# A change to a kernel

A Trainium2 kernel in raw Bass. Each change is traced through the code before it is run; then its result is given, and at the end why.

## The inputs

The reference program's inputs, by name, type and shape:

~~~text
x: float32 [1, 128, 128]
ctx_1024: float32 [1, 2048, 128]
mask_Bx1x1xS2_if1: int32 [1, 1, 1, 2048]
L0_xattn_w_sim: float32 [384]
L0_xattn_b_sim: float32 [1]
L0_xattn_W_qv: float32 [512, 128]
L0_xattn_b_qv: float32 [128]
L0_attn_Wq: float32 [128, 128]
L0_attn_bq: float32 [128]
L0_attn_Wk: float32 [128, 128]
L0_attn_bk: float32 [128]
L0_attn_Wv: float32 [128, 128]
L0_attn_bv: float32 [128]
L0_attn_Wo: float32 [128, 128]
L0_attn_bo: float32 [128]
L0_ffn_q_w: float32 [128, 128]
L0_ffn_q_b: float32 [128]
L0_ffn_k_w: float32 [128, 64]
L0_ffn_k_b: float32 [64]
L0_ffn_v_w: float32 [128, 64]
L0_ffn_v_b: float32 [64]
L0_ffn_o_w: float32 [128, 128]
L0_ffn_o_b: float32 [128]
L0_ffn_router_w: float32 [128, 8]
L0_ffn_router_b: float32 [8]
L0_ffn_w1: float32 [8, 128, 256]
L0_ffn_b1: float32 [8, 256]
L0_ffn_w2: float32 [8, 256, 128]
L0_ffn_b2: float32 [8, 128]
L1_xattn_Wq: float32 [128, 128]
L1_xattn_bq: float32 [128]
L1_xattn_Wk: float32 [128, 128]
L1_xattn_bk: float32 [128]
L1_xattn_Wv: float32 [128, 128]
L1_xattn_bv: float32 [128]
L1_xattn_Wo: float32 [128, 128]
L1_xattn_bo: float32 [128]
L1_attn_qkv_weight: float32 [384, 128]
L1_attn_proj_weight: float32 [128, 128]
L1_attn_proj_bias: float32 [128]
L1_ffn_q_nw: float32 [255, 128]
L1_ffn_q_nb: float32 [255]
L1_ffn_q_w1: float32 [256, 128, 16]
L1_ffn_q_b1: float32 [256, 16]
L1_ffn_q_w2: float32 [256, 16, 128]
L1_ffn_q_b2: float32 [256, 128]
L1_ffn_k_nw: float32 [255, 128]
L1_ffn_k_nb: float32 [255]
L1_ffn_k_w1: float32 [256, 128, 16]
L1_ffn_k_b1: float32 [256, 16]
L1_ffn_k_w2: float32 [256, 16, 128]
L1_ffn_k_b2: float32 [256, 128]
L1_ffn_v_nw: float32 [255, 128]
L1_ffn_v_nb: float32 [255]
L1_ffn_v_w1: float32 [256, 128, 16]
L1_ffn_v_b1: float32 [256, 16]
L1_ffn_v_w2: float32 [256, 16, 128]
L1_ffn_v_b2: float32 [256, 128]
L1_ffn_f_nw: float32 [255, 128]
L1_ffn_f_nb: float32 [255]
L1_ffn_f_w1: float32 [256, 128, 16]
L1_ffn_f_b1: float32 [256, 16]
L1_ffn_f_w2: float32 [256, 16, 128]
L1_ffn_f_b2: float32 [256, 128]
L2_xattn_W_q: float32 [128, 128]
L2_xattn_W_k: float32 [128, 128]
L2_xattn_W_v: float32 [128, 128]
L2_xattn_W_o: float32 [128, 128]
L2_xattn_b_o: float32 [128]
L2_attn_Wqkv: float32 [384, 128]
L2_attn_Wout: float32 [128, 128]
L2_attn_Wpos: float32 [16, 4]
L2_attn_coeffs: float32 [4, 101]
L2_ffn_ln1_scale: float32 [128]
L2_ffn_ln1_bias: float32 [128]
L2_ffn_w_qkv: float32 [128, 384]
L2_ffn_b_qkv: float32 [384]
L2_ffn_w_attnproj: float32 [128, 128]
L2_ffn_b_attnproj: float32 [128]
L2_ffn_ln2_scale: float32 [128]
L2_ffn_ln2_bias: float32 [128]
L2_ffn_w_gate: float32 [128, 8]
L2_ffn_b_gate: float32 [8]
L2_ffn_w_fc: float32 [8, 128, 512]
L2_ffn_b_fc: float32 [8, 512]
L2_ffn_w_fcproj: float32 [8, 512, 128]
L2_ffn_b_fcproj: float32 [8, 128]
L3_xattn_w_kv: float32 [128, 2048]
L3_xattn_w_q: float32 [128, 1024]
L3_xattn_w_out1: float32 [1024, 128]
L3_xattn_w_out2: float32 [128, 128]
L3_xattn_gamma: float32 [128]
L3_attn_Wq: float32 [128, 128]
L3_attn_Wk: float32 [128, 128]
L3_attn_Wv: float32 [128, 128]
L3_attn_Wm1: float32 [32, 128]
L3_attn_bm1: float32 [32]
L3_attn_Wm2: float32 [16, 32]
L3_attn_bm2: float32 [16]
L3_attn_Wproj: float32 [128, 128]
L3_attn_Wfc: float32 [512, 128]
L3_attn_Wcp: float32 [128, 512]
L3_ffn_conf_w: float32 [8, 128]
L3_ffn_conf_b: float32 [8]
L3_ffn_gate_w: float32 [8, 512, 128]
L3_ffn_up_w: float32 [8, 512, 128]
L3_ffn_down_w: float32 [8, 128, 512]
L3_ffn_wealth: float32 [8]
~~~

## The kernel

This version passes the check below. Parts that the changes do not touch are left out, as marked.

~~~python
from contextlib import ExitStack
import numpy as np
import concourse.bass as bass
from concourse import mybir
F32 = mybir.dt.float32
BF16 = mybir.dt.bfloat16
F32R = mybir.dt.float32r
I32 = mybir.dt.int32
ALU = mybir.AluOpType
ACT = mybir.ActivationFunctionType
AX = mybir.AxisListType
P = 128
CTX = 2048
KT_N = CTX // P
BANK = 512
NB = CTX // BANK
# ... lines 17 to 20 left out
DEPTH = 8
LW = 16
LEAF1 = LW * P + LW
HALF1 = LEAF1 // 2
CHAIN = 9
# ... lines 26 to 31 stand in the diff
QUADS = H // 4
UNITS = KT_N
SHOWN = 105
LEAD = 14
HELD = 16
# ... lines 37 to 65 left out
PACKS = {"first": FIRST, "const": CONST, "cols": COLS, "w_a": W_A, "w_l0f": W_L0F, "w_b": W_B, "w_c": W_C,
# ... lines 67 to 70 left out
class Steps:
    def __init__(self, sem):
        self.sem, self.order, self.value, self.taken = sem, [], {}, 0
    def plan(self, *names):
        for n in names:
            assert n not in self.value, n
            self.order.append(n)
            self.value[n] = len(self.order)
    def at(self, name):
        return self.value[name]
    def now(self, name):
        assert self.order[self.taken] == name, (self.order[self.taken], name)
        self.taken += 1
        return 1
def build(nc, dram, out, scratch):
    ctx = ExitStack()
    with ctx:
        def sb(name, shape, dt=F32):
            return ctx.enter_context(nc.sbuf_tensor(name, shape, dt))
        def sem(name):
            return ctx.enter_context(nc.semaphore(name))
        ps = ctx.enter_context(nc.psum_tensor("banks", [P, 8, BANK], F32))
        tiles = {n: sb("p_" + n, [P, width(PACKS[n])]) for n in ("first", "const", "cols", "w_a")}
        rows_t = sb("p_rows", [P, width(ROWS)])
        REG = 8192
        region_at = -(-nc.sbuf_base // 32) * 32
        region = sb("region", [P, 3 * REG])
        ctxT = sb("ctxT", [P, CTX])
        keysT = sb("keysT", [P, CTX])
# ... lines 100 to 105 stand in the diff
        xs = sb("xs", [P, 2, P])
        xb = sb("xb", [P, P])
        xn = sb("xn", [P, P])
        xnT = sb("xnT", [P, P])
        tA = sb("tA", [P, P])
# ... lines 111 to 142 left out
        quad_rows = sb("quad_rows", [P, 240])
        quad_sums = sb("quad_sums", [P, 240])
        own = sb("own", [P, 2])
        peaks = sb("peaks", [P, 2, 8])
# ... lines 147 to 152 stand in the diff
        at = {}
        for n, pack in (*((n, PACKS[n]) for n in tiles), ("rows", ROWS)):
            base = rows_t if n == "rows" else tiles[n]
            o = 0
# ... lines 157 to 165 left out
        spare = probs[:, :, :].rearrange("p a b -> p (a b)")
        weighed = region[:, 0:HELD * BANK]
# ... lines 168 to 177 left out
        sbq_at = -(-nc.sbuf_base // 32) * 32
        sbq = sb("sbq", [P, CTX])
        def over(name, shape, offset):
            return nc.alloc_sbuf_tensor_at(name, shape, F32R, offset=offset)
# ... lines 182 to 187 stand in the diff
        rows_hi = over("rows_hi", [P, CTX], probsT_at)
        rows_lo = over("rows_lo", [P, CTX], values_at)
        weights_hi = over("weights_hi", [P, KT_N, 2, P], region_at)
        weights_lo = over("weights_lo", [P, KT_N, 2, P], region_at + 4 * 2 * CTX)
        w_vo = region[:, 2 * REG + 3 * CTX:3 * REG]
        b2rows = sbq[:, 8 * P:]
        ident = at["ident"]
        T, V, A, G = (Steps(sem(n)) for n in ("tensor_steps", "vector_steps", "scalar_steps", "gpsimd_steps"))
# ... lines 196 to 201 stand in the diff
                  *("leaf1_" + t for t in "qkvf"), *("leaf0_" + t for t in "qkvf"),
                  *("leaf2_" + t for t in "qkvf"), "w_b", "w_c", "w_l2f", "l2f_b2", "w_l3f", "w_l3d", "ctx2", "bias", "keys_l1x", "keys_l2x", "rows_l2x")}
        load_n = {}
        stored = sem("stored")
# ... lines 206 to 211 left out
        def al(act, ins):
            linked["a"] += 1
            ins.then_inc(a_link, 1)
            act.wait_ge(a_link, linked["a"])
# ... lines 216 to 225 left out
        def mm(o, lhsT, rhs, start=True, stop=True):
            return nc.tensor.matmul(o, lhsT, rhs, start=start, stop=stop)
# ... lines 228 to 232 left out
        def stack_keys(sp, tag, high):
            low = G if tag == "l2x" else V
            sp.wait_ge(low.sem, low.at((tag, "low", 3)))
            for t in range(4):
                for part in range(3):
                    src = (high if part < 2 else keysT[:, :])[32 * t:32 * t + 32, :]
# ... lines 239 to 241 left out
            if tag == "l2x":
                load("rows_l2x", keys_r["l2x"][96:SHOWN, :, :].bitcast(F32), keys_r["l1x"][96:SHOWN, :, :].bitcast(F32))
# ... lines 244 to 246 left out
        def loaded(eng, name):
            eng.wait_ge(loads[name], {"node": 64, "keys_l1x": 15 * 16, "keys_l2x": 12 * 16}.get(name, 16))
        @on("sp")
        def _(sp):
            load("x", xs[:, 0, :], dram["x"])
            load("first", tiles["first"][:, :], dram["first"])
# ... lines 253 to 258 left out
            load("const", tiles["const"][:, :], dram["const"])
# ... lines 260 to 271 left out
            sp.wait_ge(G.sem, G.at("const"))
# ... lines 273 to 288 left out
        def keep(n, bank):
            for _ in range(n):
                mm(ps[:, bank, 0:P], identb[:, :], identb[:, :])
# ... lines 292 to 309 left out
        def turn_tensor(pe, tag, src, ready, bank=7, n=P):
            pe.wait_ge(V.sem, V.at(ready))
            tr(ps[0:n, bank, 0:P], src, P).then_inc(T.sem, T.now(tag + ".turned"))
        def turn_vector(dve, tag, dst, bank=7, n=P):
# ... lines 314 to 329 left out
        SCALAR_TURNS = 2
# ... lines 331 to 358 left out
        def evacuated(eng, tag, g, c):
            steps = A if c < SCALAR_TURNS else V
            eng.wait_ge(steps.sem, steps.at((tag, "e", g, c)))
        def ctx_tensor(pe, tag, nh, score, weigh_tile, fill, last=None):
# ... lines 363 to 370 left out
            def turn(g, c):
# ... lines 372 to 375 left out
                for j in range(4):
                    m = tr(ps[:, 5 + c % 2, j * P:(j + 1) * P], probs[:, g % 2, (4 * c + j) * P:(4 * c + j + 1) * P])
# ... lines 378 to 411 left out
        def ctx_vector(dve, tag, nh, scale, between=None):
            def largest(h):
                for b in QUARTERS:
                    dve.wait_ge(T.sem, T.at((tag, "s", h, b)))
                    m = nc.vector.tensor_reduce(small[:, b:b + 1], ring(h, b), AX.X, ALU.max)
                vl(dve, m)
                vl(dve, nc.vector.tensor_reduce(small[:, 4:5], small[:, 0:NB], AX.X, ALU.max))
                nc.vector.tensor_scalar(nmax[:, h:h + 1], small[:, 4:5], scale, None, ALU.mult).then_inc(
# ... lines 420 to 428 left out
        def ctx_scalar(act, tag, nh, scale):
            for g in range(nh):
# ... lines 431 to 433 left out
                for b in QUARTERS:
                    nc.scalar.activation(probs[:, g % 2, b * BANK:(b + 1) * BANK], ring(g, b), ACT.Exp,
                                         bias=nmax[:, g:g + 1], scale=scale,
# ... lines 437 to 439 left out
        def sums_vector(dve, tag, nh, dst):
            dve.wait_ge(A.sem, A.at((tag, "x", nh - 1, NB - 1)))
            vl(dve, nc.vector.tensor_reduce(small3[:, 0:nh], wsum[:, :, 0:nh].rearrange("p b h -> p h b"), AX.X, ALU.add))
# ... lines 443 to 450 left out
        def taken(eng, tag, g):
            steps = A if g == 1 else V
            eng.wait_ge(steps.sem, steps.at((tag, "e", g)))
# ... lines 454 to 464 left out
        def self_tensor(pe, tag, first=None):
            pe.wait_ge(A.sem, A.at(tag + ".q"))
            pe.wait_ge(V.sem, V.at(tag + ".k"))
            for t in range(4):
                for g in range(4):
                    r = slice(32 * g, 32 * g + 8)
                    m = mm(ps[:, g, t * P:(t + 1) * P], qT4[r, t, :], kT4[r, t, :], first is None, first is None or t == 3)
# ... lines 472 to 474 left out
            for g in range(4):
                pe.wait_ge(A.sem, A.at((tag, "exp", g)))
                for j in range(4):
                    m = tr(ps[:, TURNED[g], j * P:(j + 1) * P], probs[:, 1, (4 * g + j) * P:(4 * g + j + 1) * P])
# ... lines 479 to 490 left out
            for bank, const, name in ((5, "places", ".sums"), (4, "place", ".fold")):
                for half in range(2):
                    steps = V if half else A
                    if bank == 5:
                        pe.wait_ge(steps.sem, steps.at((tag, "gathered", half)))
                    for i, g in enumerate((half, 2 + half)):
                        o = (2 * half + i) * P
                        m = mm(ps[:, bank, 0:P], at[const][:, 96 - 32 * g:224 - 32 * g], probs[:, 1, o:o + P],
# ... lines 499 to 501 left out
        def self_vector(dve, tag, scale):
            for g in range(4):
# ... lines 504 to 506 left out
                if g % 2:
                    vl(dve, nc.vector.tensor_reduce(m4, s, AX.X, ALU.max))
                    nc.vector.tensor_scalar(m4, m4, -scale, None, ALU.mult).then_inc(V.sem, V.now((tag, "sub", g)))
                    continue
                vl(dve, nc.vector.tensor_reduce(m4, s, AX.X, ALU.max))
                nc.vector.tensor_tensor(probs[:, 1, g * BANK:(g + 1) * BANK].rearrange("p (h t) -> p h t", h=4), s,
# ... lines 513 to 518 left out
            nc.vector.tensor_copy(probs[:, 1, 2 * P:4 * P], ps[:, 7, 0:2 * P]).then_inc(V.sem, V.now((tag, "gathered", 1)))
# ... lines 520 to 523 left out
        def self_scalar(act, tag, scale):
            for g in range(4):
                act.wait_ge(V.sem, V.at((tag, "sub", g)))
                p = probs[:, 1, g * BANK:(g + 1) * BANK]
                if g % 2:
                    for j in range(4):
                        h = 4 * g + j
                        m = nc.scalar.activation(probs[:, 1, h * P:(h + 1) * P], ps[:, g, j * P:(j + 1) * P], ACT.Exp,
                                                 scale=scale, bias=nmax[:, h:h + 1])
                else:
                    m = nc.scalar.activation(p, p, ACT.Exp, scale=scale)
# ... lines 535 to 538 left out
            nc.scalar.copy(probs[:, 1, 0:2 * P], ps[:, 6, 0:2 * P]).then_inc(A.sem, A.now((tag, "gathered", 0)))
        def queries_scalar(act, tag, which, scale=1.0):
            act.wait_ge(T.sem, T.at(tag + ".q"))
            if which is None:
                nc.scalar.activation(probs[:, 0, 0:BANK], ps[:, 4, :], ACT.Copy, scale=scale).then_inc(
# ... lines 544 to 550 left out
        def top2(dve, vals, mask):
# ... lines 552 to 556 left out
            vl(dve, nc.vector.tensor_tensor(small2[:, :], small2[:, :], at["before"], ALU.mult))
            vl(dve, nc.vector.tensor_tensor(small2[:, :], small2[:, :], small3[:, :], ALU.max))
            vl(dve, nc.vector.tensor_reduce(small3[:, 0:E], v3, AX.X, ALU.add))
# ... lines 560 to 575 left out
        def moe_tensor(pe, tag, w_in, w_gate, w_out, xT, per, between):
            ng = tag_groups[tag]
            def made(g, j):
                if w_gate is None:
                    pe.wait_ge(A.sem, A.at((tag, "a", g, j)))
                elif j in (0, 3):
                    pe.wait_ge(V.sem, V.at((tag, "g", g)))
            for g in range(ng + 1):
# ... lines 584 to 594 left out
                if g:
                    for j in range(4):
# ... lines 597 to 599 left out
                        m = mm(expert(tag, e),
                               probs[:, 1, (g - 1) % 2 * BANK + j * P:(g - 1) % 2 * BANK + (j + 1) * P],
                               w_out[:, c * P:(c + 1) * P], c % per == 0, c % per == per - 1)
                    m.then_inc(T.sem, T.now((tag, "o", g - 1)))
        def moe_scalar(act, tag, func, bias):
            for g in range(tag_groups[tag]):
                act.wait_ge(T.sem, T.at((tag, "h", g)))
                o = g % 2 * BANK
                if bias is None:
                    if g >= 2:
                        act.wait_ge(V.sem, V.at((tag, "g", g - 2)))
                    nc.scalar.activation(probs[:, 0, o:o + BANK], ps[:, g % 2, :], func).then_inc(
                        A.sem, A.now((tag, "a", g)))
                else:
                    if g >= 2:
                        act.wait_ge(T.sem, T.at((tag, "o", g - 2)))
                    for j in range(4):
                        nc.scalar.activation(probs[:, 1, o + j * P:o + (j + 1) * P], ps[:, g % 2, j * P:(j + 1) * P],
                                             func, bias=bias[:, 4 * g + j:4 * g + j + 1]).then_inc(
                            A.sem, A.now((tag, "a", g, j)))
        def gate_vector(dve, tag, g):
# ... lines 621 to 623 left out
            o = g % 2 * BANK
            nc.vector.tensor_tensor(probs[:, 1, o:o + BANK], probs[:, 0, o:o + BANK], ps[:, 2 + g % 2, :],
                                    ALU.mult).then_inc(V.sem, V.now((tag, "g", g)))
        G.plan("const")
        @on("pool")
        def _(pool):
            nc.gpsimd.memset(half[:, 0:1], -0.5)
            nc.gpsimd.memset(half[:, 1:2], 0.5)
            nc.gpsimd.memset(euler[:, :], float(np.e))
# ... lines 633 to 640 left out
            nc.gpsimd.memset(vaug[:, 0:H * 9], 1.0).then_inc(G.sem, G.now("const"))
# ... lines 642 to 645 left out
        def hidden_vector(dve, g):
            z = shared[96:97, :]
            vl(dve, nc.vector.tensor_reduce(seen[96:97, 0:1], z, AX.X, ALU.min))
# ... lines 649 to 658 left out
        ramped, steps = probs[0:4, 0, 0:64], probs[0:64, 0, 64:64 + H]
        def distance_tensor(pe, i):
            if i == 1:
                loaded(pe, "const")
# ... lines 663 to 667 left out
            else:
                mm(ps[0:H, 7, 128:128 + 255], steps, at["dist"][0:64, :]).then_inc(T.sem, T.now("d.3"))
        def distance_vector(dve, i):
            dve.wait_ge(T.sem, T.at(f"d.{i}"))
            o, src = ((ramped, ps[0:4, 5, 256:320]), (steps, ps[0:64, 6, 256:256 + H]),
                      (dists[:, :], ps[0:H, 7, 128:128 + 255]))[i - 1]
            nc.vector.tensor_copy(o, src).then_inc(V.sem, V.now(f"d.{i}"))
        def l0x():
# ... lines 676 to 697 left out
            def _(pe):
                oneb = one[:, :].bitcast(BF16)[:, 0:P]
                pe.wait_ge(G.sem, G.at("const"))
                for _ in range(24):
                    mm(ps[:, 6, 0:P], oneb, oneb)
                loaded(pe, "first")
# ... lines 704 to 715 left out
                ctx_tensor(pe, tag, 1, lambda h, b: mm(ring(h, b), tA[:, :], ctxT[:, b * BANK:(b + 1) * BANK]),
# ... lines 717 to 737 left out
            def _(dve):
                loaded(dve, "x")
                dve.wait_ge(G.sem, G.at("const"))
# ... lines 741 to 751 left out
                nc.vector.tensor_reduce(s[0:1, 4:5], ps[0:1, 0, 0:P], AX.X, ALU.max,
                                        negate=True).then_inc(V.sem, V.now("l0x.rowmax"))
# ... lines 754 to 773 left out
            def _(act):
                act.wait_ge(G.sem, G.at("const"))
# ... lines 776 to 783 left out
            def _(pool):
                norm_gpsimd(pool, tag)
                loaded(pool, "first")
                loaded(pool, "const")
# ... lines 788 to 827 left out
                for i, c in enumerate(("l0f_qb", "l0f_kb", "l2f_bq", "l2f_bk")):
                    heads = four_of[:, :] if i < 2 else at["hm32"]
                    m = nc.gpsimd.tensor_tensor(own_bias[:, i, :], heads, at[c].broadcast_to([P, 4]), ALU.mult)
                m.then_inc(G.sem, G.now("wide"))
        def l0a():
# ... lines 833 to 836 left out
            V.plan("d.2", ("l1x", "low", 0), "l0a.v", "mask", "l0a.q", "l0a.k", "d.3")
            T.plan(("l1x", "kp", 2))
            turn_plan("l0a.q")
            V.plan(("l1x", "low", 1))
# ... lines 841 to 843 left out
            V.plan(("l1x", "low", 2), "l0a.c", ("l1x", "low", 3))
# ... lines 845 to 848 left out
            def _(pe):
# ... lines 850 to 859 left out
                pe.wait_ge(V.sem, V.at(("l1x", "low", 0)))
# ... lines 861 to 867 left out
                pe.wait_ge(V.sem, V.at(("l1x", "low", 1)))
# ... lines 869 to 885 left out
            def _(dve):
                dve.wait_ge(V.sem, V.at("l0x.x"))
                loaded(dve, "const")
# ... lines 889 to 895 left out
                nc.vector.tensor_scalar(seen[:, 0:1], seen[:, 2:3], float(1.0 / np.sqrt(P)), None, ALU.mult)
                nc.vector.tensor_scalar(seen[:, 3:4], seen[:, 2:3], float(-1.0 / np.sqrt(P)), None,
# ... lines 898 to 1015 left out
        def route_vector(dve, tag, bias):
# ... lines 1017 to 1019 left out
            vl(dve, nc.vector.tensor_reduce(s[:, 8:9], s[:, 0:8], AX.X, ALU.max))
# ... lines 1021 to 1023 left out
            vl(dve, nc.vector.tensor_reduce(s[:, 9:10], s[:, 0:8], AX.X, ALU.add))
# ... lines 1025 to 1042 left out
        def keys_tensor(pe, tag, wk, b, bank):
            mm(ps[:, bank, :], wk, ctxT[:, b * BANK:(b + 1) * BANK]).then_inc(T.sem, T.now((tag, "kp", b)))
        def keys_scalar(act, tag, bias, b, bank, high):
            act.wait_ge(T.sem, T.at((tag, "kp", b)))
            o = high[:, b * BANK:(b + 1) * BANK].bitcast(F32R)
# ... lines 1048 to 1052 left out
        def keys_vector(dve, tag, bias, b, bank, high):
            dve.wait_ge(A.sem, A.at((tag, "k", b)))
            c = slice(b * BANK, (b + 1) * BANK)
            if bias is None:
                m = nc.vector.tensor_tensor(keysT[:, c], ps[:, bank, :], high[:, c], ALU.subtract)
            else:
                m = nc.vector.scalar_tensor_tensor(keysT[:, c], ps[:, bank, :], bias, high[:, c], ALU.add, ALU.subtract)
            m.then_inc(V.sem, V.now((tag, "low", b)))
# ... lines 1061 to 1077 left out
        def key_scalar(act, b):
            act.wait_ge(T.sem, T.at(("l2x", "kp", b)))
            c = slice(b * BANK, (b + 1) * BANK)
            nc.scalar.copy(wide_high[:, c].bitcast(F32R), ps[:, KEY_BANKS[b], :])
            nc.scalar.copy(keysT[:, c], ps[:, KEY_BANKS[b], :]).then_inc(A.sem, A.now(("l2x", "k", b)))
        def low_gpsimd(pool, b):
            pool.wait_ge(A.sem, A.at(("l2x", "k", b)))
            c = slice(b * BANK, (b + 1) * BANK)
            nc.gpsimd.tensor_tensor(keysT[:, c], keysT[:, c], wide_high[:, c], ALU.subtract).then_inc(
                G.sem, G.now(("l2x", "low", b)))
# ... lines 1088 to 1095 left out
        def cross(tag, before, w, scale, masked, q_bias, v_bias, o_bias, pack):
            G.plan(tag + ".row4")
            start_plan(tag)
            T.plan((tag, "product", 0), (tag, "product", 1))
            A.plan((tag, "high", 0), (tag, "high", 1))
            if masked:
# ... lines 1102 to 1105 left out
            V.plan((tag, "lowq", 0), (tag, "q", 0), (tag, "lowq", 1))
            if masked:
                G.plan((tag, "q", 1), ("l2x", "low", 0), (tag, "q", 2), ("l2x", "low", 1), (tag, "q", 3), ("l2x", "low", 2),
                       ("l2x", "low", 3))
            else:
# ... lines 1111 to 1116 stand in the diff
                steps.plan(*((tag, u) for u in range(QUADS * UNITS)))
            T.plan(tag + ".o")
            V.plan(tag + ".o")
            T.plan(tag + ".y")
            V.plan(tag + ".x")
            keys = keys_r[tag]
            home = shared if masked else keysT
            hi = home[:, 3 * BANK:]
            groups = ((0,), (1, 2, 3))
            heads = at["hm32m"]
            last = QUADS * UNITS
            final = last - UNITS
# ... lines 1129 to 1134 stand in the diff
                return ps[rows, 5 if t else 4, t * P:(t + 1) * P]
            def turned(q):
                return ps[96:128, 1 if q else 6, 0:P]
            def spread(engine, t):
                return engine.tensor_tensor(query_r[:, 4 * t * P:4 * (t + 1) * P].rearrange("p (h n) -> p h n", h=4),
                                            bc(hi[:, t * P:(t + 1) * P], 1, [P, 4, P]), bc(heads, 2, [P, 4, P]), ALU.mult)
            @on("pe")
            def _(pe):
                loaded(pe, pack)
                if masked:
# ... lines 1145 to 1158 left out
                if not masked:
                    loaded(pe, "rows_l2x")
                def peak(k):
                    h, a = k // 2, k % 2
                    if h >= H:
                        return
# ... lines 1165 to 1172 stand in the diff
                        m = mm(ps[:, b, :], query_r[0:SHOWN, h * P:(h + 1) * P],
                               keys[0:SHOWN, h // 4, b * BANK:(b + 1) * BANK])
                    m.then_inc(PS.sem, PS.now((tag, h, a)))
                def turn(q):
                    pe.wait_ge(GX.sem, GX.at((tag, q)))
                    if 0 < q < QUADS - 1:
                        pe.wait_ge(VM.sem, VM.at((tag, 4 * q + 4, 0)))
                    mm(turned(q), shifts[:, q % 2, :], ident).then_inc(PX.sem, PX.now((tag, q)))
                def score(u):
# ... lines 1182 to 1184 left out
                    if u == final:
                        pe.wait_ge(VM.sem, VM.at((tag, H - 1, 1)))
                    if before_it[u] is not None:
                        pe.wait_ge(AP_.sem, AP_.at((tag, before_it[u])))
                    mm(ps[:, score_bank(u), :], keys[0:SHOWN, q, t * P:(t + 1) * P],
                       query_r[0:SHOWN, 4 * q * P:4 * (q + 1) * P]).then_inc(PU.sem, PU.now((tag, u)))
                def weigh(u):
# ... lines 1192 to 1195 left out
                    for i in range(2):
                        j = 2 * (t % 2) + i
                        v = t * VW + (2 * q + i) * PW
                        o = u % HELD * BANK + 2 * i * P
# ... lines 1200 to 1216 left out
                def key(b):
                    if b == 0:
                        loaded(pe, "w_k2")
                    if b == 1:
                        pe.wait_ge(V.sem, V.at((tag, "lowq", 1)))
# ... lines 1222 to 1226 left out
                early = {0: (key, 0), 1: (value, 0), 2: (value, 1), 3: (key, 1), 4: (key, 2), 5: (value, 2), 6: (key, 3),
                         7: (value, 3)}
                for k in range(9):
                    peak(k)
# ... lines 1231 to 1237 stand in the diff
                turn(0)
                peak(9)
                for k, us in ((10, (0, 1, 2)), (11, (3, 4)), (12, (5,)), (13, (6, 7))):
                    for u in us:
                        score(u)
                    peak(k)
                for d in range(last // RUN - 2):
                    q, c = d // 2, d % 2
                    for i in range(4):
                        peak(4 * d + LEAD + i)
# ... lines 1248 to 1253 left out
                for half in range(2):
                    for u in range(last - RUN + 4 * half, last - RUN + 4 * half + 4):
                        score(u)
                    if half:
                        pe.wait_ge(VM.sem, VM.at((tag, H - 1, 1)))
# ... lines 1259 to 1270 left out
            def _(dve):
                dve.wait_ge(V.sem, V.at(before))
                start_vector(dve, tag, o_bias)
                for i, group in enumerate(groups):
                    dve.wait_ge(A.sem, A.at((tag, "high", i)))
                    for t in group if masked else group[:1]:
                        low = hi[32:64, t * P:(t + 1 if masked else group[-1] + 1) * P]
                        o = ps[32:64, 5 if t else 4, t * P:(t + 1 if masked else group[-1] + 1) * P]
                        if masked:
                            m = nc.vector.scalar_tensor_tensor(low, o, q_bias[32:64, t:t + 1], low, ALU.add, ALU.subtract)
                        else:
                            m = nc.vector.tensor_tensor(low, o, low, ALU.subtract)
                    m.then_inc(V.sem, V.now((tag, "lowq", i)))
                    if i == 0:
                        dve.wait_ge(V.sem, V.at((tag, "lowq", 0)))
                        dve.wait_ge(G.sem, G.at(tag + ".row4"))
                        spread(nc.vector, 0).then_inc(V.sem, V.now((tag, "q", 0)))
                def peak(h, a):
                    if h >= H:
# ... lines 1290 to 1297 stand in the diff
                        if q >= 2:
                            dve.wait_ge(GX.sem, GX.at((tag, q - 2)))
                        two = peaks[:, q % 2, :].rearrange("p (h a) -> p h a", a=2)
                        nc.vector.tensor_tensor(lows[:, q % 2, :], two[:, :, 0], two[:, :, 1], ALU.min).then_inc(
                            VL.sem, VL.now((tag, q)))
                def place(q):
                    dve.wait_ge(PX.sem, PX.at((tag, q)))
                    nc.vector.tensor_tensor(
                        query_r[96:128, 4 * q * P:4 * (q + 1) * P].rearrange("p (h n) -> p h n", h=4),
# ... lines 1307 to 1313 left out
                for k in range(9):
                    peak(k // 2, k % 2)
                for q in range(QUADS):
                    place(q)
                    if masked and q == QUADS - 1:
                        routes_columns(dve)
                    for k in range(8 * q + 9, 8 * q + 17):
                        if q and k == 8 * q + 14:
                            take(q - 1)
                        peak(k // 2, k % 2)
                if masked:
# ... lines 1325 to 1329 left out
                if v_bias is not None:
                    vl(dve, m)
                    m = nc.vector.tensor_scalar(tB[:, :], tB[:, :], v_bias, None, ALU.add)
                m.then_inc(V.sem, V.now(tag + ".o"))
                end_vector(dve, tag, ps[:, 3, 0:P], xb[:, :], tag + ".y")
# ... lines 1335 to 1340 stand in the diff
                    for t in group if masked else group[:1]:
                        o = hi[0:96, t * P:(t + 1 if masked else group[-1] + 1) * P].bitcast(F32R)
                        if masked:
                            m = nc.scalar.activation(o, product(t, slice(0, 96)), ACT.Identity, bias=q_bias[0:96, t:t + 1])
# ... lines 1345 to 1350 stand in the diff
                    value_scalar(act, tag, 1, VALUE_BANKS[1])
                    key_scalar(act, 1)
                    key_scalar(act, 2)
                    value_scalar(act, tag, 2, VALUE_BANKS[2])
                    key_scalar(act, 3)
                    value_scalar(act, tag, 3, VALUE_BANKS[3])
                for u in range(last):
# ... lines 1358 to 1360 left out
                    nc.scalar.activation(weighed[:, u % HELD * BANK:(u % HELD + 1) * BANK], ps[:, score_bank(u), :], ACT.Exp,
                                         scale=seen[:, 0:1] if masked else scale).then_inc(AP_.sem, AP_.now((tag, u)))
            @on("pool")
            def _(pool):
                loaded(pool, "keys_" + tag)
                pool.wait_ge(G.sem, G.at(tag + ".row4") - 1)
                nc.gpsimd.memset(hi[96:128, :], 1.0 if masked else 0.0).then_inc(G.sem, G.now(tag + ".row4"))
                pool.wait_ge(G.sem, G.at(tag + ".row4"))
                norm_gpsimd(pool, tag)
                if not masked:
                    nc.gpsimd.memset(shifts[:, :, 0:1].rearrange("p s c -> p (s c)"), 0.0)
                pool.wait_ge(V.sem, V.at((tag, "lowq", 1)))
                for t in range(1, 4):
                    spread(nc.gpsimd, t).then_inc(G.sem, G.now((tag, "q", t)))
                    if masked and t < 3:
                        low_gpsimd(pool, t - 1)
                for q in range(QUADS):
                    shift_gpsimd(pool, tag, q)
                    if masked and q == 0:
# ... lines 1380 to 1523 left out
        def tree_chain(dve, n, base):
            h = units(n)
            for j in range(CHAIN):
# ... lines 1527 to 1536 left out
                elif j < CHAIN - 2:
# ... lines 1538 to 1541 left out
        def tree_scalar(act, n, first, last):
            h = units(n)
            if first == (PRODUCTS[n] * 4 if n in "qk" else CHAIN):
# ... lines 1545 to 1551 left out
            for j in range(first, last):
                w = unit_rows(n, j)
                m = nc.scalar.activation(w, w, ACT.Copy, scale=h[:, j:j + 1])
                if n in "vf":
                    m.then_inc(A.sem, A.now(("u", n, j)))
                elif j % 4 == 3:
                    m.then_inc(A.sem, A.now(("p", n, j // 4)))
        def routes_columns(dve):
            p1, negw, lo, lw, l2w, first, last, away = (small2[:, k:k + 1] for k in range(8))
# ... lines 1561 to 1564 left out
            nc.vector.tensor_tensor_reduce(junk, ge, route_at[:, 8:8 + DEPTH - 1], 1.0, 0.0, ALU.mult, ALU.add, first)
            vl(dve, nc.vector.tensor_tensor_reduce(small2[:, 32:32 + DEPTH - 1], ge, route_at[:, 16:16 + DEPTH - 1], 1.0, 0.0,
                                                   ALU.mult, ALU.add, last))
            nc.vector.tensor_scalar(negw, last, float(P), None, ALU.subtract)
            vl(dve, nc.vector.tensor_scalar(away, first, 1.0, p1, ALU.add, ALU.subtract))
# ... lines 1570 to 1590 left out
        def nodes_tensor(pe, first, count, bank, name):
            for j in range(count):
                for t in range(2):
                    o = (first + j) * NODES + t * P
                    m = mm(ps[:, bank, (2 * j + t) * P:(2 * j + t + 1) * P], nodew[:, o:o + P], xnT[:, :])
            m.then_inc(T.sem, T.now(name))
        def turns_vector(dve, first, count, bank, name):
            nc.vector.tensor_tensor(turns[:, place_of(first):place_of(first) + count, :, :].rearrange("p n t k -> p (n t) k"),
                                    ps[:, bank, 0:2 * count * P].rearrange("p (n k) -> p n k", k=P),
                                    bc(node_above[:, 2 * first:2 * (first + count)], 2, [P, 2 * count, P]),
# ... lines 1601 to 1603 left out
        def leaves_tensor(pe, first, count, bank, name):
            for j in range(count):
                for t in range(2):
                    m = mm(ps[:, bank, j * LEAVES:(j + 1) * LEAVES], turns[:, place_of(first + j), t, :], routes[:, t, :],
                           t == 0, t == 1)
            m.then_inc(T.sem, T.now(name))
        def leaves_vector(dve, first, count, bank, name):
            at_leaf = leaf_at[:, first:first + count]
            vl(dve, nc.vector.tensor_reduce(at_leaf, ps[:, bank, 0:count * LEAVES].rearrange("p (n k) -> p n k", n=count),
                                            AX.X, ALU.max))
            nc.vector.tensor_scalar(leaf_no[:, 4 + first:4 + first + count], at_leaf, 2.0, None, ALU.mult).then_inc(
                V.sem, V.now(name + ".even"))
            nc.vector.tensor_scalar(leaf_no[:, 8 + first:8 + first + count], at_leaf, 2.0, 1.0, ALU.mult, ALU.add)
            nc.vector.tensor_copy(leaf_no[:, first:first + count], at_leaf).then_inc(V.sem, V.now(name))
        def l1f():
# ... lines 1619 to 1690 left out
            def _(dve):
# ... lines 1692 to 1719 left out
                vl(dve, nc.vector.tensor_reduce(s[:, 0:1], ps[:, 0, 0:P], AX.X, ALU.max))
                nc.vector.tensor_scalar(s[:, 1:2], s[:, 0:1], -1.0 / np.sqrt(float(P)), None,
# ... lines 1722 to 1746 left out
            def _(act):
# ... lines 1748 to 1755 left out
                nc.scalar.activation(tF[:, :], ps[:, 0, 0:P], ACT.Exp, bias=s[:, 1:2], scale=float(1.0 / np.sqrt(P)),
# ... lines 1757 to 1779 left out
        def l2a():
# ... lines 1781 to 1790 left out
            def _(pe):
                loaded(pe, "bias")
                def bias(g):
                    mm(ps[:, g, :], at["flip"], biases[:, g * BANK:(g + 1) * BANK], True, False)
# ... lines 1795 to 1818 left out
            def _(act):
                queries_scalar(act, tag, None, float(8 ** -0.5))
# ... lines 1821 to 1828 left out
        def l2f():
# ... lines 1830 to 1856 left out
            def _(pe):
# ... lines 1858 to 1888 left out
                def place(e):
                    pe.wait_ge(V.sem, V.at(("l2f.perm", e)))
                    pe.wait_ge(V.sem, V.at(("l2f.eo", e)))
                    return mm(ps[:, 6, 0:P], perm[:, e * P:(e + 1) * P], probs[:, 0, e * P:(e + 1) * P], e == 0, e == E - 1)
# ... lines 1893 to 1899 left out
            def affine(dve, ready, name, dst, scale, bias):
                dve.wait_ge(V.sem, V.at(ready))
                vl(dve, nc.vector.tensor_tensor(dst[:, :], xn[:, :], scale, ALU.mult))
                nc.vector.tensor_tensor(dst[:, :], dst[:, :], bias, ALU.add).then_inc(V.sem, V.now(name))
            @on("dve")
            def _(dve):
# ... lines 1906 to 1927 left out
                self_vector(dve, tag, float(8 ** -0.5))
# ... lines 1929 to 1945 left out
                for e in range(E):
                    dve.wait_ge(T.sem, T.at((tag, "o", (3, 3, 3, 3, 5, 5, 6, 7)[e])))
                    nc.vector.tensor_tensor(probs[:, 0, e * P:(e + 1) * P], expert(tag, e), b2rows[:, e * P:(e + 1) * P],
# ... lines 1949 to 1951 left out
            def _(act):
# ... lines 1953 to 1958 left out
                self_scalar(act, tag, float(8 ** -0.5))
# ... lines 1960 to 1974 left out
        def l3x():
# ... lines 1976 to 1984 left out
            for g in range(H):
# ... lines 1986 to 1996 left out
                elif g:
# ... lines 1998 to 2047 left out
            def high(k, i):
                return nc.scalar.copy(of_group(query_r[:, :], k, i), queries(k, i))
            def rest(k, i):
                return nc.vector.tensor_tensor(of_group(query_lo[:, :], k, i), queries(k, i),
                                               of_group(query_r[:, :].bitcast(F32), k, i), ALU.subtract)
            @on("pe")
            def _(pe):
# ... lines 2055 to 2070 left out
                def score(h, b):
                    hi, lo = query_r[:, h * P:(h + 1) * P], query_lo[:, h * P:(h + 1) * P]
                    c = slice(b * BANK, (b + 1) * BANK)
                    mm(ps[:, b, :], hi, ctx_hi[:, c], True, False)
                    mm(ps[:, b, :], hi, ctx_lo[:, c], False, False)
# ... lines 2076 to 2086 left out
                def turn(g, c):
# ... lines 2088 to 2093 left out
                    for j in range(4):
                        m = tr(ps[:, 4 + c % 2, j * P:(j + 1) * P], probs[:, g % 2, (4 * c + j) * P:(4 * c + j + 1) * P])
                    m.then_inc(T.sem, T.now((tag, "t", g, c)))
                def weigh(p, cs):
# ... lines 2098 to 2104 left out
                    for c in cs:
                        pe.wait_ge(V.sem, V.at((tag, "e", 2 * p + 1, c)))
                        for t in range(4 * c, 4 * c + 4):
                            hi, lo = (of[:, t, :, :].rearrange("p a b -> p (a b)") for of in (weights_hi, weights_lo))
                            rhi, rlo = rows_hi[:, t * P:(t + 1) * P], rows_lo[:, t * P:(t + 1) * P]
                            mm(o, rhi, hi, t == 0, False)
                            mm(o, rhi, lo, False, False)
                            m = mm(o, rlo, hi, False, t == KT_N - 1)
# ... lines 2113 to 2127 left out
                for g in range(H):
# ... lines 2129 to 2142 left out
                    elif g:
# ... lines 2144 to 2157 left out
            def _(dve):
                dve.wait_ge(V.sem, V.at("l2f.x"))
                start_vector(dve, tag, None)
                def heads(k):
# ... lines 2162 to 2165 left out
                heads(0)
# ... lines 2167 to 2169 left out
                def largest(h, half):
                    dve.wait_ge(T.sem, T.at((tag, "s", h, half)))
                    return nc.vector.tensor_reduce(small[:, half:half + 1], ps[:, 2 * half:2 * half + 2, :], AX.XY, ALU.max)
# ... lines 2173 to 2176 left out
                def low(g, c):
# ... lines 2178 to 2200 left out
                heads(1)
                heads(2)
                for g in range(H):
                    if g + 1 < H:
                        largest(g + 1, 0)
                    low(g, 0)
                    low(g, 1)
# ... lines 2208 to 2218 left out
                    low(g, 2)
                    low(g, 3)
# ... lines 2221 to 2237 left out
            def _(act):
                table(2, ACT.Exp)
                act.wait_ge(T.sem, T.at(("l3x.qk", 0)))
                for i in range(2):
                    high(0, i).then_inc(A.sem, A.now(("l3x.qhi", i)))
                def weight(g, half):
# ... lines 2244 to 2247 left out
                    o = half * 2 * BANK
                    nc.scalar.activation(probs[:, g % 2, o:o + 2 * BANK],
                                         ps[:, 2 * half:2 * half + 2, :].rearrange("p a b -> p (a b)"), ACT.Exp,
                                         bias=nmax[:, g:g + 1], scale=0.125,
# ... lines 2252 to 2262 left out
                high(1, 1).then_inc(A.sem, A.now(("l3x.qhi", 2)))
                for g in range(H):
# ... lines 2265 to 2277 left out
                    if g < 2:
                        act.wait_ge(T.sem, T.at(("l3x.qk", 2 + g)))
                        high(2, g).then_inc(A.sem, A.now(("l3x.qhi", 3 + g)))
# ... lines 2281 to 2293 left out
        def l3a():
# ... lines 2295 to 2417 left out
            def _(act):
                act.wait_ge(T.sem, T.at("l3a.z"))
                act.wait_ge(V.sem, V.at("l3a.nb"))
                nc.scalar.activation(tB[0:H, :], ps[0:H, 7, 0:P], ACT.Exp, bias=s[0:H, 0:1],
                                     scale=-1.0).then_inc(A.sem, A.now("l3a.z"))
                def copy_half(dst, name, first, h):
                    act.wait_ge(T.sem, T.at((name, h)))
                    nc.scalar.copy(dst[:, h * BANK:(h + 1) * BANK], ps[:, first + h, :]).then_inc(A.sem, A.now((name, h)))
                copy_half(kx, "l3a.k", 0, 0)
                for h in range(2):
                    act.wait_ge(T.sem, T.at(("l3a.s", h)))
                    nc.scalar.activation(dx[:, h * BANK:(h + 1) * BANK], ps[:, 6 + h, :], ACT.Identity, bias=one[:, 0:1],
                                         scale=-1.0).then_inc(A.sem, A.now(("l3a.d", h)))
# ... lines 2431 to 2433 left out
                for h in range(2):
                    act.wait_ge(T.sem, T.at(("l3a.fc", h)))
                    nc.scalar.copy(probs[:, 0, (2 * h + 4) * P:(2 * h + 6) * P], ps[:, 6 + h, 0:2 * P]).then_inc(
# ... lines 2437 to 2443 left out
        def l3f():
# ... lines 2445 to 2465 left out
            def _(dve):
# ... lines 2467 to 2474 left out
                nc.vector.tensor_reduce(s[:, 40:41], s[:, 16:24], AX.X, ALU.max, negate=True).then_inc(V.sem, V.now("l3f.bm"))
# ... lines 2476 to 2495 left out
            def _(act):
                act.wait_ge(V.sem, V.at("l3f.conf"))
                nc.scalar.activation(s[:, 8:16], s[:, 0:8], ACT.Exp, scale=-1.0).then_inc(A.sem, A.now("l3f.conf"))
# ... lines 2499 to 2571 left out
    c["before"] = np.tile((e[None, :] < e[:, None]).reshape(1, E * E), (P, 1))
# ... lines 2573 to 2602 left out
        return np.ascontiguousarray(np.concatenate(got, axis=1))
# ... lines 2604 to 2607 left out
        return np.concatenate([m, np.zeros_like(m)], axis=2).reshape(-1, P)
# ... lines 2609 to 2668 left out
~~~

## The check

Each version is built for the chip and then run in the instruction-level simulator with its race detector on. The run must end, and the outputs must be finite and agree with the reference within bounds. A version can fail by a data race, a semaphore race, a deadlock, NaN or inf, wrong values, a read of memory that it has not written, or a refusal by the build. The simulator fills memory that was never written with NaN and refuses most reads of bytes that still belong to an earlier tile.

## Change 1, to the kernel above

~~~diff
--- before.py
+++ after.py
@@ -26,6 +26,7 @@
 LEAF = LEAF1 + LW * P + P
 EPS = 1e-5
 HIDDEN = -2.0 ** 99
+HIGHEST = float(np.finfo(np.float32).max)
 PAIRS = H // 2
 PW = 18
 VW = PAIRS * PW
@@ -100,6 +101,7 @@
         w_k2 = sb("w_k2", [P, P])
         values_at = -(-nc.sbuf_base // 32) * 32
         values_t = sb("values", [P, KT_N * VW + 16])
+        probs_at = -(-nc.sbuf_base // 32) * 32
         probs = sb("probs", [P, 2, CTX])
         probsT_at = -(-nc.sbuf_base // 32) * 32
         probsT = sb("probsT", [P, 4, BANK])
@@ -147,6 +149,7 @@
         lows = sb("lows", [P, 2, 4])
         shifts = sb("shifts", [P, 2, 32])
         shift_rows = sb("shift_rows", [P, 4])
+        heads_off = sb("heads_off", [P, 4])
         values = values_t[:, 0:CTX].rearrange("p (t n) -> p t n", n=P)
         shared = sb("shared", [P, 16 * P])
         nodew = shared[:, 0:4 * NODES + 1]
@@ -182,6 +185,7 @@
         keys_r = {"l1x": over("keys_l1x", [P, 4, CTX], region_at + 4 * REG),
                   "l2x": over("keys_l2x", [P, 4, CTX], region_at + 8 * REG)}
         query_r = over("query_r", [P, CTX], sbq_at)
+        query_off = over("query_off", [P, BANK], probs_at)
         query_lo = over("query_lo", [P, CTX], region_at + 8 * REG)
         ctx_hi = over("ctx_hi", [P, CTX], region_at + 8 * REG + 4 * CTX)
         ctx_lo = over("ctx_lo", [P, CTX], region_at + 8 * REG + 8 * CTX)
@@ -196,6 +200,7 @@
         PS, PU, PV, PX = (Steps(sem(n)) for n in ("peak_scores", "turned_scores", "weighed_units", "turned_shifts"))
         VM, VL, VQ, VO = (Steps(sem(n)) for n in ("peaks_found", "quad_peaks", "shifts_placed", "quads_taken"))
         GX, AP_ = (Steps(sem(n)) for n in ("shifts_split", "units_weighted"))
+        PD, AR, AN = (Steps(sem(n)) for n in ("halves_apart", "rises_made", "queries_off"))
         v_link, a_link, g_link = sem("vector_link"), sem("scalar_link"), sem("gpsimd_link")
         loads = {n: sem("loaded_" + n) for n in
                  ("x", "first", "w_k2", "const", "cols", "rows", "w_a", "ctxT", "ctx", "mask", "w_l0f", "l0f_b2", "node",
@@ -1111,6 +1116,10 @@
                 G.plan(*((tag, "q", t) for t in range(1, 4)))
             PS.plan(*((tag, h, a) for h in range(H) for a in range(2)))
             VM.plan(*((tag, h, a) for h in range(H) for a in range(2)))
+            first = () if masked else range(8)
+            for steps in (PD, AR):
+                steps.plan(*((tag, k) for k in first))
+            AN.plan(*((tag, h) for h in range(len(first) // 2)))
             for steps in (VL, GX, PX, VQ, VO):
                 steps.plan(*((tag, q) for q in range(QUADS)))
             for steps in (PU, PV, AP_):
@@ -1129,6 +1138,8 @@
             def score_bank(u):
                 return 4 + u % 3 if u < final else (2, 3, 4, 5, 6)[(u - final) % 5]
             before_it = {u: max((v for v in range(u) if score_bank(v) == score_bank(u)), default=None) for u in range(last)}
+            def two_banks(k):
+                return k % 4 if k in first else k % 2
             def taken_quad(q):
                 return home[:, q * P:(q + 1) * P]
             def product(t, rows):
@@ -1165,8 +1176,20 @@
                     if h % 4 == 0 and a == 0:
                         queries = G if h else V
                         pe.wait_ge(queries.sem, queries.at((tag, "q", h // 4)))
+                    if k in first:
+                        i = two_banks(k)
+                        if h >= 2:
+                            pe.wait_ge(VM.sem, VM.at((tag, h - 2, a)))
+                        if a == 0:
+                            pe.wait_ge(AN.sem, AN.at((tag, h)))
+                        low, high = (keys[0:SHOWN, 0, b * BANK:(b + 1) * BANK] for b in (2 * a, 2 * a + 1))
+                        q = query_r[0:SHOWN, h * P:(h + 1) * P]
+                        mm(ps[:, 2 * i + 1, :], query_off[0:SHOWN, h * P:(h + 1) * P], low, True, False)
+                        mm(ps[:, 2 * i + 1, :], q, high, False, True).then_inc(PD.sem, PD.now((tag, k)))
+                        mm(ps[:, 2 * i, :], q, low).then_inc(PS.sem, PS.now((tag, h, a)))
+                        return
                     if h:
-                        pe.wait_ge(VM.sem, VM.at((tag, h - 1, a)))
+                        pe.wait_ge(VM.sem, VM.at((tag, h - 2 if h == 4 and first else h - 1, a)))
                     if h % 4 == 1 and h > 4 and not a:
                         pe.wait_ge(VQ.sem, VQ.at((tag, h // 4 - 1)))
                     for b in (2 * a, 2 * a + 1):
@@ -1231,7 +1254,7 @@
                     if masked and k < 8:
                         step, b = early[k]
                         step(b)
-                    elif not masked and k:
+                    elif k == 8:
                         keep(6, 7)
                 if masked:
                     pe.wait_ge(A.sem, A.at((tag, "v", 3)))
@@ -1290,8 +1313,14 @@
                         return
                     dve.wait_ge(PS.sem, PS.at((tag, h, a)))
                     i = 2 * (h % 4) + a
-                    nc.vector.tensor_reduce(peaks[:, h // 4 % 2, i:i + 1], ps[:, 2 * a:2 * a + 2, :], AX.XY, ALU.max,
-                                            negate=True).then_inc(VM.sem, VM.now((tag, h, a)))
+                    if 2 * h + a in first:
+                        dve.wait_ge(AR.sem, AR.at((tag, 2 * h + a)))
+                        rise = probs[:, 1, i % 4 * BANK:(i % 4 + 1) * BANK]
+                        nc.vector.tensor_tensor_reduce(rise, ps[:, 2 * (i % 4), :], rise, -1.0, HIGHEST, ALU.add, ALU.min,
+                                                       peaks[:, 0, i:i + 1]).then_inc(VM.sem, VM.now((tag, h, a)))
+                    else:
+                        nc.vector.tensor_reduce(peaks[:, h // 4 % 2, i:i + 1], ps[:, 2 * a:2 * a + 2, :], AX.XY, ALU.max,
+                                                negate=True).then_inc(VM.sem, VM.now((tag, h, a)))
                     if i == 7:
                         q = h // 4
                         dve.wait_ge(VM.sem, VM.at((tag, h, 1)))
@@ -1335,6 +1364,9 @@
             @on("act")
             def _(act):
                 table(3 if masked else 4, ACT.Exp)
+                if first:
+                    loaded(act, "const")
+                    al(act, nc.scalar.activation(heads_off[:, :], heads, ACT.Copy, scale=-1.0))
                 loaded(act, "keys_" + tag)
                 for i, group in enumerate(groups):
                     act.wait_ge(T.sem, T.at((tag, "product", i)))
@@ -1345,6 +1377,16 @@
                         else:
                             m = nc.scalar.copy(o, ps[0:96, 5 if t else 4, t * P:(group[-1] + 1) * P])
                     m.then_inc(A.sem, A.now((tag, "high", i)))
+                if first:
+                    act.wait_ge(V.sem, V.at((tag, "lowq", 0)))
+                    act.wait_ge(G.sem, G.at(tag + ".row4"))
+                    for h in range(4):
+                        nc.scalar.activation(query_off[:, h * P:(h + 1) * P], hi[:, 0:P], ACT.Copy,
+                                             scale=heads_off[:, h:h + 1]).then_inc(AN.sem, AN.now((tag, h)))
+                    for k in first:
+                        act.wait_ge(PD.sem, PD.at((tag, k)))
+                        nc.scalar.activation(probs[:, 1, k % 4 * BANK:(k % 4 + 1) * BANK], ps[:, 2 * two_banks(k) + 1, :],
+                                             ACT.Relu).then_inc(AR.sem, AR.now((tag, k)))
                 if masked:
                     key_scalar(act, 0)
                     value_scalar(act, tag, 0, VALUE_BANKS[0])
~~~

### Trace

1. The diff, hunk by hunk.
   - `HIGHEST` is the fp32 maximum.
   - `probs_at` records the byte address of `probs`.
   - `heads_off` is a new [128, 4] SBUF tile.
   - `query_off` is an F32R tensor of its own, [128, 512], placed over `probs[:, 0, 0:512]`.
   - New semaphores are `PD`, `AR`, `AN`.
   - Plans: `first = () if masked else range(8)`; `PD` and `AR` get 8 steps, `AN` gets 4.
   - `two_banks(k)` returns k % 4 for the first eight half-heads.
   - PE `peak(k)` for k in 0..7 writes banks 2i and 2i+1 with i = k % 4, hence all of banks 0 to 7. At h = 4 the wait becomes `VM` of h - 2.
   - `keep(6, 7)` moves from `elif not masked and k` to `elif k == 8`.
   - The DVE peak uses `tensor_tensor_reduce` on bank 2i and on `probs[:, 1, ...]`.
   - ACT makes `heads_off`, `query_off` and eight Relu rises.

2. Which call is unmasked? The masked branch plans `("l2x", "low", 0)` inside `cross`, and `if not masked: loaded(pe, "rows_l2x")` stands in the PE body. So masked is l1x and unmasked is l2x. The new path runs in l2x with `home = keysT` and `hi = keysT[:, 1536:]`.

3. Is the arithmetic right? Bank 2i+1 receives -q·low with start, then q·high with stop, giving high - low. Relu gives the rise. The DVE adds low, multiplies by -1.0 and takes a min from `HIGHEST`: the negated maximum over both banks, which is what the old `negate=True` maximum gave. The argument order matches the existing call `tensor_tensor_reduce(junk, ge, ..., 1.0, 0.0, ALU.mult, ALU.add, first)`. Only one tensor input is PSUM, as the Trainium skill's PSUM page requires of VectorE. The value holds.

4. Are `query_off` rows 0..104 written before use? ACT writes all 128 rows from `hi[:, 0:P]`. Rows 0..95 come from its own `high` copies, rows 32..63 are replaced by DVE before `lowq 0`, and rows 96..127 by the pool memset before `row4`. ACT waits on `(tag, "lowq", 0)` and on `row4`. `heads_off` is linked by `al` after `loaded(act, "const")`. PE waits `AN` at (tag, h) when a == 0, and a == 1 follows on the same queue. This closes.

5. Do the counts agree? `PD`: one increment per k from PE, eight. `AR`: eight from ACT. `AN`: four. `VM` and `PS` keep one per (h, a) in the order k = 0, 1, 2, and so on. In l1x `first` is empty, nothing is planned and nothing is taken. No cycle appears: PE k = 4 waits `VM(0, 0)`, which waits `AR` 0 and `PS(0, 0)`, both fed by k = 0.

6. Bank reuse inside the eight. k = 4 reuses banks 0 and 1 after `VM(0, 0)`; DVE issued that after waiting `AR` 0, so both ACT's read of bank 1 and DVE's of bank 0 are over. k = 7 reuses banks 6 and 7 after `VM(1, 1)`. k = 8 (h = 4, a = 0) writes banks 0 and 1 after `VM(2, 0)`, that is k = 4. k = 9 writes banks 2 and 3 after `VM(2, 1)`, k = 5. `rise` slot k % 4 is rewritten by ACT after `PD(k)`, which follows the PE's wait on `VM` for k - 4. These close.

7. First use of banks 4 to 7: what lived there? `product` uses bank 4 for t = 0 and bank 5 for t = 1..3. k = 2 (h = 1, a = 0, i = 2) writes banks 5 and 4. Readers of bank 5 are ACT's `high 1` copy and DVE's `lowq 1`, which reads `ps[32:64, 5, P:4P]`. ACT's read precedes its `AN` increments in queue order. DVE's order is `lowq 0`, `spread`, with increment `("q", 0)`, then `lowq 1`. Is PE at k = 2 held until `lowq 1`? Its printed waits are `V` at `("q", 0)`, taken at k = 0, and `AN` at h = 1. `AN` rests on `lowq 0` and `row4`. The plan puts `("q", 0)` before `("lowq", 1)`, and the `VM` wait needs h >= 2. So the printed lines do not order PE's write to bank 5 with DVE's read of it. Left-out PE lines before `peak` might hold a wait, so this one is strong but not fully closed.

8. The moved `keep(6, 7)`. Its definition is `keep(n, bank)`, so this is six matmuls into `ps[:, 7, 0:P]`. It now runs after `peak(8)` only. In l2x, k = 7 has i = 3: PE writes the difference into bank 7, increments `PD` 7, and ACT then reads bank 7 through `ps[:, 2 * two_banks(k) + 1, :]` for the Relu. What stands on PE between `PD` 7 and the keep? The k = 7 matmul into bank 6, then `peak(8)`: a wait on `G` at `("q", 1)`, a wait on `VM(2, 0)` (value 5 within this call), and two matmuls into banks 0 and 1. `VM(2, 0)` covers k = 4, whose `AR` is the fifth; ACT's Relu of k = 7 is the eighth. Neither wait reaches it.

9. Could pool's `("q", 1)` carry ACT's k = 7? Pool's `spread` waits for `("lowq", 1)` on `V`, which comes before every peak on DVE, so it cannot. The next wait that implies k = 7 is `turn(0)` through `GX`, which comes after the keep. So PE writes columns 0..127 of bank 7 while ACT's Relu may still read them, with nothing between. The skill's PSUM page says TensorE writing and ScalarE reading one bank and quadrant at once is a collision and colliding reads return wrong data.

10. The same `elif k == 8` is also true in l1x, where the keep was absent before. After `early[7]`, `value(3)`, the keep writes bank 7 before `pe.wait_ge(A.sem, A.at((tag, "v", 3)))`. Whether `KEY_BANKS` or `VALUE_BANKS` names bank 7 is left out, so nothing is claimed there.

11. Other users of `probs` in l2x: earlier layers end before DVE passes `V.at(before)`, and ACT's `lowq 0` wait follows that. Loads into `spare` are in left-out lines. `turn(0)` writes bank 6 after `GX`, hence after all four heads' peaks. `score` uses banks 4 to 6 for u < `final`, after `turn(0)`. These close.

12. Weighing. The arithmetic, counts and most bank reuse hold. Two orderings are missing: PE's keep into bank 7 against ACT's eighth Relu, which the printed lines establish, and PE's k = 2 into bank 5 against DVE's `lowq 1`. The engines are likely to be near each other in time at the first, and a race detector that follows waits would report either. If neither is reported, a wrong value from an overwritten difference is the next outcome. The forecast is a data race on a PSUM bank.

Verdict before the run: it fails with a data race (chance of passing: 8 in 100).

### Result

The version failed with a data race.

~~~text
PsumBankConflict: PSUM bank conflict (core 0): Activation READ(banks) and the earlier PE WRITE(banks) both use PSUM bank 7, partitions 0-31, and nothing orders them: the earlier instruction is PE instruction #578 and engine Activation is only synchronized with PE instructions through #570.
Prior Instruction I-739 :  PE Matmult out=[dt.float32@banks_set+3584:[[4096, 128], [1, 128]]] in=[dt.bfloat16@identb_set:[[128, 128], [1, 128]], dt.bfloat16@identb_set:[[128, 128], [1, 128]]] start_tensor_calc=True stop_tensor_calc=True tile_size=(128, 128) tile_position=(0, 0) 
Current Instruction I-5680 : ACT TensorCopy wait:S[tensor_steps]>=73 out=[dt.float32@values_set+1728:[[2320, 128], [18, 32], [1, 16]]] in=[dt.float32@banks_set+3584:[[4096, 128], [1, 512]]]  update:S[scalar_steps]++1
~~~

## Trying a fix

Step 10 left this place open. The prior instruction, PE #578, multiplies `identb` by `identb` into offset 3584, which is 7 * 512: the `keep` into bank 7. The current one is ACT's copy into `values` at 1728, which is 3 * 4 * `VW`: value tile 3 of l1x, read from bank 7. `elif k == 8` dropped `not masked`, so l1x runs the keep after `value(3)` and before PE waits for `("v", 3)`; ACT is synchronized only through #570. Restoring the condition removes those matmuls from l1x, where none stood. The change has two more gaps in l2x: the keep needs `AR` of k = 7 first (step 8), and k = 2 needs `("lowq", 1)` before it writes bank 5 (step 7).

~~~diff
--- before.py
+++ after.py
@@ -1179,4 +1179,6 @@
                     if k in first:
                         i = two_banks(k)
+                        if k == 2:
+                            pe.wait_ge(V.sem, V.at((tag, "lowq", 1)))
                         if h >= 2:
                             pe.wait_ge(VM.sem, VM.at((tag, h - 2, a)))
@@ -1255,5 +1257,6 @@
                         step, b = early[k]
                         step(b)
-                    elif k == 8:
+                    elif not masked and k == 8:
+                        pe.wait_ge(AR.sem, AR.at((tag, 7)))
                         keep(6, 7)
                 if masked:
~~~

l1x loses the keep, so ACT's copy of value tile 3 has no PE writer beside it. In l2x both new waits name steps already planned: `AR` 7 needs only `PD` 7, issued before the keep, and `("lowq", 1)` precedes every DVE peak, so no cycle or count changes. The risk is that l2x had not been checked with the change: left-out users of banks 6 and 7 or of `probs` may conflict, or the rounded difference may miss a bound. Chance of passing: 77 in 100.

The patched version passed the check.

The pass confirms the restored `not masked`; the patched version was not run on a chip. It cures the reported fault. Neither l2x wait was tested alone, and left-out lines may already order k = 2. The keep gives up its overlap with the eighth rise. "`AR` 7 needs only `PD` 7" is false: ACT first needs the earlier rises, `lowq 0` and `row4`. "value tile 3" is quarter 3, key tiles 12 to 15.

## Why change 1 failed

The rule comes from the message: two engines that use one PSUM bank in the same 32-partition quadrant must be ordered. Before the change `elif not masked and k:` protected l1x, since no keep ran there beside the value copies. A chip could be harmed: the Trainium skill's PSUM page says such a collision raises an error and spoils reads, and a keep landing first would replace products in columns 0 to 127.

The trace in hindsight. The outcome was reached by a different pair: steps 8 and 9 blamed the same `keep(6, 7)` against the l2x Relu. That pair fits the printed waits but was not reported; the patched version orders it with the wait for `AR` at k = 7.

Step 10 stood at the reported pair and stopped because the bank tables were left out; the message settles that quarter 3 uses bank 7.

Step 12 is false in "Two orderings are missing": its list lacks the reported pair, and it counts the bank 5 pair as missing although step 7 had left that open.

Step 7's bank 5 doubt is settled by no run. The patched version closes it either way with its wait at k = 2.

What steps 9 and 11 say of `GX` rests on the left-out `shift_gpsimd`.

To carry over. When a filler matmul's guard is rewritten in code shared by two calls, work out for each call in which loop trips it now runs. Check that every other engine's use of the filler's PSUM bank in the same quadrants is ordered with it, and that a reader of an earlier result there comes before it.
